# A change to a kernel

A Trainium2 kernel in raw Bass. Each change is traced through the code before it is run; then its result is given, and at the end why.

## The inputs

The reference program's inputs, by name, type and shape:

~~~text
L0_attn_x: float32 [4, 1024, 256]
L0_attn_W_kvd: float32 [256, 64]
L0_attn_b_kvd: float32 [64]
L0_attn_W_ku: float32 [64, 2048]
L0_attn_b_ku: float32 [2048]
L0_attn_W_vu: float32 [64, 2048]
L0_attn_b_vu: float32 [2048]
L0_attn_W_kr: float32 [64, 1024]
L0_attn_b_kr: float32 [1024]
L0_attn_W_qd: float32 [256, 192]
L0_attn_b_qd: float32 [192]
L0_attn_W_qu: float32 [192, 2048]
L0_attn_b_qu: float32 [2048]
L0_attn_W_qr: float32 [192, 1024]
L0_attn_b_qr: float32 [1024]
L0_attn_W_o: float32 [2048, 256]
L0_attn_b_o: float32 [256]
L0_ffn_weight: float32 [256, 256]
L0_ffn_bias: float32 [256]
~~~

## The kernel

This version passes the check below. Parts that the changes do not touch are left out, as marked.

~~~python
from contextlib import ExitStack
import numpy as np
import concourse.bass as bass
from concourse import mybir
F32 = mybir.dt.float32
F32R = mybir.dt.float32r
BF16 = mybir.dt.bfloat16
ACT = mybir.ActivationFunctionType
ALU = mybir.AluOpType
AX = mybir.AxisListType
ds = bass.ds
P = 128
NB, SEQ, HID = 4, 1024, 256
NH, HD, RD = 16, 128, 64
KVC, QC = 64, 192
NT = SEQ // P
HALF = SEQ // 2
PAIRS = NH // 2
SCALE = float(np.float32(1.0 / np.sqrt(HD + RD)))
EPS = 1e-5
MASKED = 1.0e30
LONG_SHORT = tuple((NT - 1 - n, n) for n in range(NT // 2))
BLOCKS = len(LONG_SHORT)
SCORE_ITEMS = 4
GROUPS = 5
assert all((long + 2) // 2 + (short + 2) // 2 == GROUPS for long, short in LONG_SHORT)
ROPE_K, QUERY_X, QUERY_Y = range(3)
PROJ_ITEMS = 3
PROJECTED_AFTER = {(0, 1): ROPE_K, (0, 3): QUERY_X, (1, 1): QUERY_Y}
LN_STEPS = 9
PHASE_ITEMS = 8
ROPE_OPS, HI_OPS = 10, 4
STEP_ITEMS = BLOCKS * SCORE_ITEMS + PROJ_ITEMS
BATCH_ITEMS = PHASE_ITEMS + PAIRS * STEP_ITEMS
assert BATCH_ITEMS % 2 == 0
WQ = 2 * 2 * P
WK = P
WP_COLS = 2 * WQ + 2 * WK
WV_COLS = 2 * 2 * HID
def build(nc, x, W_kvd, b_kvd, W_ku, b_ku, W_vu, b_vu, W_kr, b_kr, W_qd, b_qd, W_qu, b_qu, W_qr, b_qr,
          W_o, b_o, W_ffn, b_ffn, cos_t, sin_t, out):
    wp_dram = nc.dram_tensor("wp_scratch", (PAIRS, P, WP_COLS), F32R).ap()
    wv_dram = nc.dram_tensor("wv_scratch", (PAIRS, P, WV_COLS), F32R).ap()
    with ExitStack() as ctx:
        def sb(name, shape, dt=F32):
            return ctx.enter_context(nc.sbuf_tensor(name, shape, dt))
        T = dict(
            ident=sb("ident", [P, P]),
            ident_bf=sb("ident_bf", [P, P], BF16),
            mask_bf=sb("mask_bf", [P, P], BF16),
            cos_k=sb("cos_k", [P, SEQ]), sin_k=sb("sin_k", [P, SEQ]),
            scale_x=sb("scale_x", [P, SEQ]), scale_y=sb("scale_y", [P, SEQ]), sin_q=sb("sin_q", [P, SEQ]),
            w_down=sb("w_down", [P, 2, QC + KVC]), b_down=sb("b_down", [P, 2]),
            ffn_t=sb("ffn_t", [P, 2, HID]),
            bias_out=sb("bias_out", [P, HID]),
            bias_p=sb("bias_p", [P, PAIRS, 3]),
            wc=sb("wc", [P, 2, NH]), c0=sb("c0", [P, NH]),
# ... lines 58 to 61 left out
def prepare(nc, T, W_kvd, b_kvd, W_ku, b_ku, W_vu, b_vu, W_kr, b_kr, W_qd, b_qd, W_qu, b_qu, W_qr, b_qr,
            W_o, b_o, W_ffn, b_ffn, cos_t, sin_t, wp_dram, wv_dram):
    with ExitStack() as ctx:
        ctx.enter_context(nc.allow_non_contiguous_dma(reason="biases as columns: a few thousand elements, once"))
        def sb(name, shape, dt=F32):
            return ctx.enter_context(nc.sbuf_tensor(name, shape, dt))
        def sem(name):
            return ctx.enter_context(nc.semaphore(name))
        ident, ident_bf, mask_bf = T["ident"], T["ident_bf"], T["mask_bf"]
        bias_p, wc, c0 = T["bias_p"], T["wc"], T["c0"]
        qu = sb("qu", [P, 2, 2 * HD])
        ku = sb("ku", [P, 2 * HD])
        vu = sb("vu", [P, 2 * HD])
        wo = sb("wo", [P, 2, HID])
        qr = sb("qr", [P, 2, 2 * RD])
        kr = sb("kr", [P, 2 * RD])
        cols = sb("cols", [P, 3, 2])
        turned = sb("turned", [P, 2, 4 * P])
        bvu_wide = sb("bvu_wide", [P, 2, P])
        bprod = sb("bprod", [P, 2])
        ones = sb("ones", [P, P])
        wq_full = sb("wq_full", [P, 2, 2, P])
        wk_full = sb("wk_full", [P, P])
        wv_full = sb("wv_full", [P, 2, HID])
        wp_parts = sb("wp_parts", [P, WP_COLS], F32R)
        wv_parts = sb("wv_parts", [P, 2, 2, HID], F32R)
        ffn = sb("ffn", [P, 2, HID])
        alpha = sb("alpha", [P, 2])
        ffn_bin = sb("ffn_bin", [P, 2, HID])
        b_rows = sb("b_rows", [P, 2, HID])
        turn_ps = ctx.enter_context(nc.psum_tensor("turn_ps", [P, 2, 4 * P], F32))
        fold_ps = ctx.enter_context(nc.psum_tensor("fold_ps", [P, 2, 512], F32))
        bias_ps = ctx.enter_context(nc.psum_tensor("bias_ps", [P, 512], F32))
        ffn_ps = ctx.enter_context(nc.psum_tensor("ffn_ps", [P, 512], F32))
        const_loaded = sem("const_loaded")
        pair_loaded = sem("pair_loaded")
        ident_made = sem("ident_made")
        turned_ps_full = sem("turned_ps_full")
        turned_ready = sem("turned_ready")
        fold_full = sem("fold_full")
        wide_ready = sem("wide_ready")
        rope_cols = sem("rope_cols")
        wq_ready = sem("wq_ready")
        hi_ready = sem("hi_ready")
        parts_ready = sem("parts_ready")
        parts_stored = sem("parts_stored")
        ffn_step = sem("ffn_step")
        ffn_turned = sem("ffn_turned")
        dve_step = sem("dve_step")
        CONST_DMAS = 2 + 2 + 3 + 2 + 1 + 4
        PAIR_DMAS = 3 + 2 + 2 + 1 + 3 + 2 + 3
        block = ctx.enter_context(nc.Block())
        def halves(i):
            return slice(64 * i, 64 * i + 64)
        @block.sync
        def _(sp):
            with sp.Fori(0, PAIRS) as p:
                sp.wait_ge(parts_ready, p * 6)
                two_heads = ds(p * (2 * HD), 2 * HD)
                sp.dma_start(qu[:, 0, :], W_qu[0:P, two_heads]).then_inc(pair_loaded, 16)
                sp.dma_start(wo[:, :, :], W_o[ds(p * (2 * HD), 2 * HD), :].rearrange("(h p) n -> p h n", p=P)).then_inc(pair_loaded, 16)
                sp.dma_start(qr[:, 0, :], W_qr[0:P, ds(p * (2 * RD), 2 * RD)]).then_inc(pair_loaded, 16)
                for i in range(2):
                    sp.dma_start(qu[halves(i), 1, :], W_qu[P:QC, two_heads]).then_inc(pair_loaded, 16)
                    sp.dma_start(ku[halves(i), :], W_ku[:, two_heads]).then_inc(pair_loaded, 16)
                    sp.dma_start(vu[halves(i), :], W_vu[:, two_heads]).then_inc(pair_loaded, 16)
                    sp.dma_start(qr[halves(i), 1, :], W_qr[P:QC, ds(p * (2 * RD), 2 * RD)]).then_inc(pair_loaded, 16)
                    sp.dma_start(kr[halves(i), :], W_kr[:, ds(p * (2 * RD), 2 * RD)]).then_inc(pair_loaded, 16)
                for i, b in enumerate((b_qu, b_ku, b_vu)):
                    sp.dma_start(cols[:, i, :], b[ds(p * (2 * HD), 2 * HD)].rearrange("(h p) -> p h", p=P)).then_inc(pair_loaded, 16)
        @block.gpsimd
        def _(pool):
            def load(to, source):
                pool.dma_start(to, source).then_inc(const_loaded, 16)
            load(T["cos_k"][:, :], cos_t)
            load(T["sin_k"][:, :], sin_t)
            load(T["w_down"][:, :, 0:QC], W_qd.rearrange("(c p) n -> p c n", p=P))
            load(T["w_down"][:, :, QC:QC + KVC], W_kvd.rearrange("(c p) n -> p c n", p=P))
            column = lambda b: b.rearrange("(p a) -> p a", a=1)
            load(T["b_down"][:, 0:1], column(b_qd[0:P]))
            load(T["b_down"][0:64, 1:2], column(b_qd[P:QC]))
            load(T["b_down"][64:P, 1:2], column(b_kvd))
            load(b_rows[:, 0, :], b_o.partition_broadcast(P))
            load(b_rows[:, 1, :], b_ffn.partition_broadcast(P))
            load(ffn[:, :, :], W_ffn.rearrange("(c p) n -> p c n", p=P))
            bq = b_qr.rearrange("(p h d) -> h d p", h=2, d=RD)
            bk = b_kr.rearrange("(p h d) -> h d p", h=2, d=RD)
            for rows, head in ((slice(64, P), 0), (slice(0, 64), 1)):
                load(bias_p[rows, :, ROPE_K], bk[head])
                load(bias_p[rows, :, QUERY_X + head], bq[head])
            pool.memset(ident[:, :], 0.0).then_inc(ident_made, 1)
            pool.memset(mask_bf[:, :], 0.0).then_inc(ident_made, 1)
            pool.memset(ones[:, :], 1.0).then_inc(ident_made, 1)
            pool.wait_ge(ident_made, 3)
            pool.affine_select(out=ident[:, :], in_=ident[:, :], compare_op=ALU.not_equal, fill=1.0, base=0,
                               pattern=[[-1, P]], channel_multiplier=1).then_inc(ident_made, 1)
            pool.affine_select(out=mask_bf[:, :], in_=mask_bf[:, :], compare_op=ALU.is_ge, fill=MASKED, base=0,
                               pattern=[[-1, P]], channel_multiplier=1).then_inc(ident_made, 1)
            pool.wait_ge(ident_made, 5)
            pool.tensor_copy(ident_bf[:, :], ident[:, :]).then_inc(ident_made, 1)
        @block.tensor
        def _(pe):
            pe.wait_ge(ident_made, 6)
            with pe.Fori(0, PAIRS) as p:
                pe.wait_ge(pair_loaded, p * (16 * PAIR_DMAS) + 16 * PAIR_DMAS)
                for h in range(2):
                    pe.transpose(turn_ps[:, h, 0:P], qu[:, 0, h * P:(h + 1) * P], ident[:, :])
                    pe.transpose(turn_ps[:, h, P:2 * P], qu[:, 1, h * P:(h + 1) * P], ident[:, :])
                    pe.transpose(turn_ps[:, h, 2 * P:3 * P], ku[:, h * P:(h + 1) * P], ident[:, :])
                    pe.transpose(turn_ps[:, h, 3 * P:4 * P], vu[:, h * P:(h + 1) * P], ident[:, :]).then_inc(turned_ps_full, 1)
                pe.wait_ge(wide_ready, p * 2 + 2)
                pe.wait_ge(parts_ready, p * 6)
                for h in range(2):
                    pe.wait_ge(turned_ready, p * 2 + h + 1)
                    w = turned[:, h, :]
                    qa, qb, kk, vv = (w[:, i * P:(i + 1) * P] for i in range(4))
                    f = fold_ps[:, h, :]
                    pe.matmul(f[:, 0:64], qa, kk[:, 0:64], start=True, stop=True)
                    pe.matmul(f[:, 64:128], qb, kk[:, 0:64], start=True, stop=True)
                    pe.matmul(f[:, 128:129], qa, cols[:, 1, h:h + 1], start=True, stop=True)
                    pe.matmul(f[:, 129:130], qb, cols[:, 1, h:h + 1], start=True, stop=True)
                    pe.matmul(f[:, 130:131], kk, cols[:, 0, h:h + 1], start=True, stop=True)
                    pe.matmul(f[:, 131:132], ones[:, :], bprod[:, h:h + 1], start=True, stop=True)
                    pe.matmul(f[:, 256:512], vv, wo[:, h, :], start=True, stop=True).then_inc(fold_full, 1)
                for h in range(2):
                    mm = pe.matmul(bias_ps[:, 0:HID], bvu_wide[:, h, :], wo[:, h, :], start=(h == 0), stop=(h == 1))
                mm.then_inc(fold_full, 1)
            pe.wait_ge(ffn_step, 6)
            for o in range(2):
                for i in range(2):
                    mm = pe.transpose(ffn_ps[:, i * HID + o * P:i * HID + (o + 1) * P], ffn_bin[:, o, i * P:(i + 1) * P], ident[:, :])
            mm.then_inc(ffn_turned, 1)
        @block.scalar
        def _(act):
            with act.Fori(0, PAIRS) as p:
                for h in range(2):
                    act.wait_ge(turned_ps_full, p * 2 + h + 1)
                    act.activation(turned[:, h, :], turn_ps[:, h, :], ACT.Identity).then_inc(turned_ready, 1)
                act.wait_ge(parts_ready, p * 6)
                act.activation(wq_full[:, 0, :, 64:P], qr[:, :, 0:RD], ACT.Identity)
                act.activation(wq_full[:, 1, :, 0:64], qr[:, :, RD:2 * RD], ACT.Identity)
                act.activation(wk_full[:, 64:P], kr[:, 0:RD], ACT.Identity)
                act.activation(wk_full[:, 0:64], kr[:, RD:2 * RD], ACT.Identity).then_inc(rope_cols, 1)
                act.wait_ge(wq_ready, p * 2 + 2)
                act.wait_ge(rope_cols, p + 1)
                act.wait_ge(parts_stored, p * 32)
                act.activation(wp_parts[:, 0:WQ], wq_flat(wq_full), ACT.Identity).then_inc(hi_ready, 1)
                act.activation(wp_parts[:, 2 * WQ:2 * WQ + WK], wk_full[:, :], ACT.Identity).then_inc(hi_ready, 1)
                act.activation(wv_parts[:, :, 0, :], wv_full[:, :, :], ACT.Identity).then_inc(hi_ready, 1)
                act.wait_ge(hi_ready, p * 3 + 3)
                act.wait_ge(parts_ready, p * 6 + 6)
                act.dma_start(wp_dram[ds(p, 1)].rearrange("a p c -> p (a c)").bitcast(F32), wp_parts[:, :].bitcast(F32)).then_inc(parts_stored, 16)
                act.dma_start(wv_dram[ds(p, 1)].rearrange("a p c -> p (a c)").bitcast(F32),
                              wv_parts[:, :, :, :].rearrange("p a b c -> p (a b c)").bitcast(F32)).then_inc(parts_stored, 16)
            act.wait_ge(parts_stored, PAIRS * 32)
        @block.vector
        def _(dve):
            dve.wait_ge(const_loaded, 16 * CONST_DMAS)
            dve.tensor_reduce(alpha[:, :], ffn[:, :, :], AX.X, ALU.add, apply_absolute_value=True).then_inc(ffn_step, 1)
            dve.tensor_scalar(ffn_bin[:, :, :], ffn[:, :, :], 0.0, 2.0, ALU.is_ge, ALU.mult).then_inc(ffn_step, 1)
            dve.wait_ge(ffn_step, 2)
            dve.tensor_scalar(alpha[:, :], alpha[:, :], 1.0 / HID, None, ALU.mult).then_inc(ffn_step, 1)
            dve.wait_ge(ffn_step, 3)
            for o in range(2):
                last = dve.tensor_scalar(ffn_bin[:, o, :], ffn_bin[:, o, :], 1.0, alpha[:, o:o + 1], ALU.subtract, ALU.mult)
            last.then_inc(ffn_step, 1)
            dve.wait_ge(ffn_step, 4)
            dve.tensor_tensor(ffn_bin[:, :, :], ffn_bin[:, :, :], ffn[:, :, :], ALU.subtract).then_inc(ffn_step, 1)
            dve.wait_ge(ffn_step, 5)
            dve.tensor_tensor(ffn_bin[:, :, :], ffn_bin[:, :, :], ffn[:, :, :], ALU.add).then_inc(ffn_step, 1)
            for scale_t, content, rope in ((T["scale_x"], slice(0, 64), slice(64, P)), (T["scale_y"], slice(64, P), slice(0, 64))):
                dve.memset(scale_t[content, :], -SCALE)
                dve.tensor_scalar(scale_t[rope, :], T["cos_k"][rope, :], -SCALE, None, ALU.mult)
            dve.tensor_scalar(T["sin_q"][:, :], T["sin_k"][:, :], -SCALE, None, ALU.mult)
            dve.tensor_tensor(T["bias_out"][:, :], b_rows[:, 0, :], b_rows[:, 1, :], ALU.add).then_inc(dve_step, 1)
            with dve.Fori(0, PAIRS) as p:
                dve.wait_ge(pair_loaded, p * (16 * PAIR_DMAS) + 16 * PAIR_DMAS)
                dve.tensor_copy(bvu_wide[:, :, :], cols[:, 2, :].unsqueeze(2).to_broadcast([P, 2, P])).then_inc(wide_ready, 1)
                dve.tensor_tensor(bprod[:, :], cols[:, 0, :], cols[:, 1, :], ALU.mult).then_inc(wide_ready, 1)
                dve.wait_ge(rope_cols, p + 1)
                for h in range(2):
                    dve.wait_ge(fold_full, p * 3 + h + 1)
                    f = fold_ps[:, h, :]
                    to = 64 * h
                    dve.tensor_copy(wq_full[:, h, :, to:to + 64], f[:, 0:128].rearrange("p (b c) -> p b c", b=2))
                    dve.tensor_copy(bias_p[to:to + 64, ds(p, 1), QUERY_X + h], f[to:to + 64, 130:131])
                    dve.tensor_scalar(wc[:, :, ds(p * 2 + h, 1)], f[:, 128:130].rearrange("p (b c) -> p b c", b=2), SCALE, None, ALU.mult)
                    dve.tensor_scalar(c0[:, ds(p * 2 + h, 1)], f[:, 131:132], SCALE, None, ALU.mult)
                    dve.tensor_copy(wv_full[:, h, :], f[:, 256:512]).then_inc(wq_ready, 1)
                dve.wait_ge(fold_full, p * 3 + 3)
                dve.wait_ge(dve_step, p + 1)
                dve.tensor_tensor(T["bias_out"][:, :], bias_ps[:, 0:HID], T["bias_out"][:, :], ALU.add).then_inc(dve_step, 1)
                dve.wait_ge(hi_ready, p * 3 + 3)
                hi = wp_parts[:, :].bitcast(F32)
                dve.tensor_tensor(wp_parts[:, WQ:2 * WQ], wq_flat(wq_full), hi[:, 0:WQ], ALU.subtract).then_inc(parts_ready, 2)
                dve.tensor_tensor(wp_parts[:, 2 * WQ + WK:], wk_full[:, :], hi[:, 2 * WQ:2 * WQ + WK], ALU.subtract).then_inc(parts_ready, 2)
                dve.tensor_tensor(wv_parts[:, :, 1, :], wv_full[:, :, :], wv_parts[:, :, 0, :].bitcast(F32), ALU.subtract).then_inc(parts_ready, 2)
            dve.wait_ge(ffn_turned, 1)
            dve.tensor_copy(T["ffn_t"][:, :, :].rearrange("p a c -> p (a c)"), ffn_ps[:, :]).then_inc(ffn_step, 1)
def wq_flat(w):
    return w[:, :, :, :].rearrange("p a b c -> p (a b c)")
def layer(nc, T, x, wp_dram, wv_dram, out):
    with ExitStack() as ctx:
        def sb(name, shape, dt=F32):
            return ctx.enter_context(nc.sbuf_tensor(name, shape, dt))
        def sem(name):
            return ctx.enter_context(nc.semaphore(name))
        ident, ident_bf, mask_bf = T["ident"], T["ident_bf"], T["mask_bf"]
        w_down, b_down, bias_p = T["w_down"], T["b_down"], T["bias_p"]
# ... lines 271 to 286 left out
        swapped, k_rope, q_x, q_y = (sb(n, [P, SEQ]) for n in ("swapped", "k_rope", "q_x", "q_y"))
# ... lines 288 to 294 left out
        ring = [ctx.enter_context(nc.psum_tensor(f"ring{i}", [P, SEQ], F32)) for i in range(2)]
        turn = [ctx.enter_context(nc.psum_tensor(f"turn{i}", [P, 512], F32)) for i in range(2)]
        u_ps = ctx.enter_context(nc.psum_tensor("u_ps", [P, 512], F32))
        o_ps = ctx.enter_context(nc.psum_tensor("o_ps", [P, 2, HID], F32))
# ... lines 299 to 306 left out
        swap_done, rope_step, hi_step, k_lo_ready = sem("swap_done"), sem("rope_step"), sem("hi_step"), sem("k_lo_ready")
        min_ready = sem("min_ready")
        exp_ready = sem("exp_ready")
        turn_full, turned_hi, turned_ready = sem("turn_full"), sem("turned_hi"), sem("turned_ready")
# ... lines 311 to 313 left out
        SPREAD_DMAS = 4 + 8
        SWAP_DMAS = 4
        def projected(n, x, last):
            return None if last and n >= BLOCKS else PROJECTED_AFTER.get((n % BLOCKS, x))
# ... lines 318 to 325 left out
        RING_ITEMS = {last: ring_items(last) for last in (False, True)}
        def item_of(n, x, last):
            return RING_ITEMS[last].index((n, x))
        def item_of_projection(step, k, last):
            return RING_ITEMS[last].index((step, k, None))
        def groups_of(n):
            return [(w, qt, kt, min(2, qt + 1 - kt)) for w, qt in enumerate(LONG_SHORT[n % BLOCKS])
                    for kt in range(0, qt + 1, 2)]
        def probs_of(n, w, h):
            long, short = LONG_SHORT[n % BLOCKS]
            return probs[n % 2][h][:, (long + 1) * P * w:][:, 0:((long, short)[w] + 1) * P]
        class At:
            def __init__(self, b, j):
                self.item = b * BATCH_ITEMS + j * (2 * STEP_ITEMS) + FIRST
                self.step = b * PAIRS + j * 2
                self.pair = j * 2
                self.block = b * (PAIRS * BLOCKS) + j * (2 * BLOCKS)
        FIRST = PHASE_ITEMS + PROJ_ITEMS
        def slot_of(i):
            return (FIRST + i) % 2
        @block.sync
        def _(sp):
            def swap(evacuations, m, which):
                sp.wait_ge(evacuated, evacuations)
                if which == 1:
                    sp.wait_ge(rope_step, m * ROPE_OPS + 3)
                for rows, source in ((0, k_rope if which == 0 else q_y), (64, k_rope if which == 0 else q_x)):
                    for a, b in ((rows, rows + 32), (rows + 32, rows)):
                        sp.dma_start(swapped[a:a + 32, :], source[b:b + 32, :]).then_inc(swap_done, 16)
            def load_wp(pair, projected):
                sp.wait_ge(ring_full, projected)
                sp.dma_start(wp[:, :].bitcast(F32), wp_dram[ds(pair, 1)].rearrange("a p c -> p (a c)").bitcast(F32)).then_inc(wp_loaded, 16)
            def load_wv(pair, slot, blocks_done):
                sp.wait_ge(acc_ready, blocks_done * 2)
                sp.dma_start(wv[slot][:, :, :, :].rearrange("p a b c -> p (a b c)").bitcast(F32),
                             wv_dram[ds(pair, 1)].rearrange("a p c -> p (a c)").bitcast(F32)).then_inc(wv_loaded, 16)
            def step(at, slot, last=False):
                m = at.step + slot + 1
                swap(m * PROJ_ITEMS + 1, m, 0)
                swap(m * PROJ_ITEMS + PROJ_ITEMS, m, 1)
                if not last:
                    load_wp(at.pair + slot + 2, at.item + slot * STEP_ITEMS + item_of_projection(0, QUERY_Y, False) + 1)
                load_wv(at.pair + slot + 1, 1 - slot, at.block + slot * BLOCKS)
            with sp.Fori(0, NB) as b:
                at = At(b, 0)
                load_wp(0, b * BATCH_ITEMS + 1)
                load_wv(0, 0, at.block)
                sp.wait_ge(down_hi, b * 2 + 2)
                sp.wait_ge(down_lo, b * 2 + 2)
                for rows, part in ((slice(0, 64), qb_kv_hi), (slice(64, P), qb_kv_lo)):
                    sp.dma_start(qb_stack[rows, :].bitcast(F32), part[0:64, :].bitcast(F32)).then_inc(spread, 16)
                    sp.dma_start(kv_stack[rows, :].bitcast(F32), part[64:P, :].bitcast(F32)).then_inc(spread, 16)
                for s in range(2):
                    for keys, part in ((k_hi[s], qb_kv_hi), (k_lo[s], qb_kv_lo)):
                        sp.dma_start(keys[0][0:64, :].bitcast(F32), part[64:P, :].bitcast(F32)).then_inc(spread, 16)
                        sp.dma_start(keys[1][64:P, :].bitcast(F32), part[64:P, :].bitcast(F32)).then_inc(spread, 16)
                m = b * PAIRS
                swap(m * PROJ_ITEMS + 1, m, 0)
                swap(m * PROJ_ITEMS + PROJ_ITEMS, m, 1)
                load_wp(1, b * BATCH_ITEMS + FIRST)
                with sp.Fori(0, PAIRS // 2 - 1) as j:
                    step(At(b, j), 0)
                    step(At(b, j), 1)
                step(At(b, PAIRS // 2 - 1), 0, last=True)
                sp.wait_ge(acc_ready, (at.block + PAIRS * BLOCKS) * 2)
                sp.dma_start(out[ds(b, 1)].rearrange("a (t p) d -> p (a t) d", p=P), acc[:, :, :]).then_inc(stored, 16)
            sp.wait_ge(stored, 16 * NB)
        @block.gpsimd
        def _(pool):
            def rope(b, k, slot):
                m = b * PAIRS + k
                done = [m * ROPE_OPS]
                def step(to, a, b, op, *waits):
                    pool.wait_ge(rope_step, done[0])
                    for semaphore, value in waits:
                        pool.wait_ge(semaphore, value)
                    pool.tensor_tensor(to, a, b, op).then_inc(rope_step, 1)
                    done[0] = done[0] + 1
                swaps = m * (32 * SWAP_DMAS)
                all_ = (slice(None), slice(None))
                step(k_rope[all_], k_rope[all_], T["cos_k"][all_], ALU.mult, (swap_done, swaps + 16 * SWAP_DMAS))
                step(swapped[all_], swapped[all_], T["sin_k"][all_], ALU.mult)
                step(k_rope[all_], k_rope[all_], swapped[all_], ALU.add)
                step(q_x[all_], q_x[all_], T["scale_x"][all_], ALU.mult, (swap_done, swaps + 32 * SWAP_DMAS))
                step(q_y[all_], q_y[all_], T["scale_y"][all_], ALU.mult)
                step(swapped[all_], swapped[all_], T["sin_q"][all_], ALU.mult)
                for q, rows in ((q_x, slice(64, P)), (q_y, slice(0, 64))):
                    step(q[rows, :], q[rows, :], swapped[rows, :], ALU.add)
                for h, q in ((0, q_x), (1, q_y)):
                    step(q_lo[slot][h][all_], q[all_], q_hi[slot][h][:, :].bitcast(F32), ALU.subtract,
                         (hi_step, m * HI_OPS + 3 + h))
            with pool.Fori(0, NB) as b:
                pool.wait_ge(x_free, b * 2)
                pool.dma_start(x_sb[:, :, :], x[ds(b, 1)].rearrange("a (t p) d -> p (a t) d", p=P)).then_inc(x_loaded, 16)
                pool.wait_ge(xn_ready, b + 1)
                for t in range(NT):
                    pool.tensor_tensor(x_sb[:, t, :], x_sb[:, t, :], T["bias_out"][:, :], ALU.add).then_inc(residual_ready, 1)
                rope(b, 0, 0)
                with pool.Fori(0, PAIRS // 2 - 1) as j:
                    rope(b, j * 2 + 1, 1)
                    rope(b, j * 2 + 2, 0)
                rope(b, PAIRS - 1, 1)
        @block.scalar
        def _(act):
            def evacuate(k, pair, item, slot_ring):
                act.wait_ge(ring_full, item + 1)
                act.activation((k_rope, q_x, q_y)[k][:, :], ring[slot_ring][:, :], ACT.Identity,
                               bias=bias_p[:, ds(pair, 1), k]).then_inc(evacuated, 1)
            def high_keys(m, slot):
                act.wait_ge(rope_step, m * ROPE_OPS + 3)
                for h, rows in ((1, slice(0, 64)), (0, slice(64, P))):
                    act.activation(k_hi[slot][h][rows, :], k_rope[rows, :], ACT.Identity).then_inc(hi_step, 1)
            def high_queries(m, h, slot):
                act.wait_ge(rope_step, m * ROPE_OPS + 7 + h)
                act.activation(q_hi[slot][h][:, :], (q_x, q_y)[h][:, :], ACT.Identity).then_inc(hi_step, 1)
            def exponent(at, n, x):
                h, w = divmod(x, 2)
# ... lines 443 to 447 left out
            def turned_high(at, n, g):
                width, r = groups_of(n)[g][3] * 2 * P, n * GROUPS + g
                act.wait_ge(turn_full, (at.block + n) * GROUPS + g + 1)
                act.activation(probs_hi[:, r % 4, 0:width], turn[r % 2][:, 0:width], ACT.Identity).then_inc(turned_hi, 1)
            def u_high(at, n, w):
                act.wait_ge(u_full, (at.block + n) * 2 + w + 1)
                act.activation(u_hi[w][:, :], u_ps[:, 0:2 * P], ACT.Identity).then_inc(u_hi_ready, 1)
            def double_step(at, first=False, last=False):
                for n in range(2 * BLOCKS + (1 if last else 0)):
# ... lines 457 to 523 left out
            def turned_low(at, n, g):
                width, r = groups_of(n)[g][3] * 2 * P, n * GROUPS + g
                dve.wait_ge(turned_hi, (at.block + n) * GROUPS + g + 1)
                dve.tensor_tensor(probs_lo[:, r % 4, 0:width], turn[r % 2][:, 0:width],
                                  probs_hi[:, r % 4, 0:width].bitcast(F32), ALU.subtract).then_inc(turned_ready, 1)
            def u_low(at, n, w):
                dve.wait_ge(u_hi_ready, (at.block + n) * 2 + w + 1)
                dve.tensor_tensor(u_lo[w][:, :], u_ps[:, 0:2 * P], u_hi[w][:, :].bitcast(F32), ALU.subtract).then_inc(u_ready, 1)
# ... lines 532 to 542 left out
            def low_keys(m, slot):
                for h, rows in ((1, slice(0, 64)), (0, slice(64, P))):
                    dve.wait_ge(hi_step, m * HI_OPS + 2 - h)
                    dve.tensor_tensor(k_lo[slot][h][rows, :], k_rope[rows, :], k_hi[slot][h][rows, :].bitcast(F32),
                                      ALU.subtract).then_inc(k_lo_ready, 1)
# ... lines 548 to 731 left out
            def head_ready(step, h):
                pe.wait_ge(rope_step, step * ROPE_OPS + ROPE_OPS - 1 + h)
                pe.wait_ge(hi_step, step * HI_OPS + HI_OPS - 1 + h)
                pe.wait_ge(k_lo_ready, step * 2 + 2)
# ... lines 736 to 818 left out
_INS = ["L0_attn_x", "L0_attn_W_kvd", "L0_attn_b_kvd", "L0_attn_W_ku", "L0_attn_b_ku", "L0_attn_W_vu", "L0_attn_b_vu",
# ... lines 820 to 825 left out
    cos, sin = np.cos(angle), np.sin(angle)
    return np.concatenate([cos] * 4, 0), np.concatenate([-sin, sin, -sin, sin], 0)
def kernel(**inputs):
# ... lines 829 to 832 left out
    cos_t, sin_t = rope_tables()
    given = [(name, inputs[name]) for name in _INS] + [("cos", cos_t), ("sin", sin_t)]
    for name, a in given:
        a = np.ascontiguousarray(a)
        arrays[f"in_{name}"] = a
        args.append(nc.dram_tensor(f"in_{name}", a.shape, mybir.dt.from_np(a.dtype), kind="ExternalInput").ap())
    out = nc.dram_tensor("out_0", (NB, SEQ, HID), F32, kind="ExternalOutput").ap()
# ... lines 840 to 843 left out
~~~

## The check

Each version is built for the chip and then run in the instruction-level simulator with its race detector on. The run must end, and the outputs must be finite and agree with the reference within bounds. A version can fail by a data race, a semaphore race, a deadlock, NaN or inf, wrong values, a read of memory that it has not written, or a refusal by the build. The simulator fills memory that was never written with NaN and refuses most reads of bytes that still belong to an earlier tile.

## Change 1, to the kernel above

~~~diff
--- before.py
+++ after.py
@@ -48,8 +48,7 @@
             ident=sb("ident", [P, P]),
             ident_bf=sb("ident_bf", [P, P], BF16),
             mask_bf=sb("mask_bf", [P, P], BF16),
-            cos_k=sb("cos_k", [P, SEQ]), sin_k=sb("sin_k", [P, SEQ]),
-            scale_x=sb("scale_x", [P, SEQ]), scale_y=sb("scale_y", [P, SEQ]), sin_q=sb("sin_q", [P, SEQ]),
+            cos=sb("cos", [P, SEQ]), sin=sb("sin", [P, SEQ]),
             w_down=sb("w_down", [P, 2, QC + KVC]), b_down=sb("b_down", [P, 2]),
             ffn_t=sb("ffn_t", [P, 2, HID]),
             bias_out=sb("bias_out", [P, HID]),
@@ -69,86 +68,73 @@
             return ctx.enter_context(nc.semaphore(name))
         ident, ident_bf, mask_bf = T["ident"], T["ident_bf"], T["mask_bf"]
         bias_p, wc, c0 = T["bias_p"], T["wc"], T["c0"]
-        qu = sb("qu", [P, 2, 2 * HD])
-        ku = sb("ku", [P, 2 * HD])
-        vu = sb("vu", [P, 2 * HD])
-        wo = sb("wo", [P, 2, HID])
-        qr = sb("qr", [P, 2, 2 * RD])
-        kr = sb("kr", [P, 2 * RD])
-        cols = sb("cols", [P, 3, 2])
-        turned = sb("turned", [P, 2, 4 * P])
-        bvu_wide = sb("bvu_wide", [P, 2, P])
-        bprod = sb("bprod", [P, 2])
+        wo = sb("wo", [P, NH, HID])
+        qr = sb("qr", [P, 2, NH * RD])
+        kr = sb("kr", [P, NH * RD])
+        cols = sb("cols", [P, 3, NH])
+        bvu_wide = sb("bvu_wide", [P, NH, P])
+        bprod = sb("bprod", [P, NH])
         ones = sb("ones", [P, P])
-        wq_full = sb("wq_full", [P, 2, 2, P])
-        wk_full = sb("wk_full", [P, P])
-        wv_full = sb("wv_full", [P, 2, HID])
-        wp_parts = sb("wp_parts", [P, WP_COLS], F32R)
-        wv_parts = sb("wv_parts", [P, 2, 2, HID], F32R)
+        qu_a, qu_b = sb("qu_a", [P, 4 * HD]), sb("qu_b", [64, 4 * HD])
+        ku, vu = sb("ku", [64, 4 * HD]), sb("vu", [64, 4 * HD])
+        QA, QB, VU, KU = (slice(i * P, (i + 1) * P) for i in range(4))
+        KU_BKU = slice(3 * P + 64, 4 * P + 1)
+        turned = [sb(f"turned{i}", [P, 2, 4 * P + 1]) for i in range(2)]
+        wq_full = [sb(f"wq_full{i}", [P, 2, 2, P]) for i in range(2)]
+        wk_full = [sb(f"wk_full{i}", [P, P]) for i in range(2)]
+        wv_full = [sb(f"wv_full{i}", [P, 2, HID]) for i in range(2)]
+        wp_parts = [sb(f"wp_parts{i}", [P, WP_COLS], F32R) for i in range(2)]
+        wv_parts = [sb(f"wv_parts{i}", [P, 2, 2, HID], F32R) for i in range(2)]
         ffn = sb("ffn", [P, 2, HID])
         alpha = sb("alpha", [P, 2])
         ffn_bin = sb("ffn_bin", [P, 2, HID])
         b_rows = sb("b_rows", [P, 2, HID])
-        turn_ps = ctx.enter_context(nc.psum_tensor("turn_ps", [P, 2, 4 * P], F32))
+        turn_ps = [ctx.enter_context(nc.psum_tensor(f"turn_ps{i}", [P, 2, 4 * P], F32)) for i in range(2)]
         fold_ps = ctx.enter_context(nc.psum_tensor("fold_ps", [P, 2, 512], F32))
         bias_ps = ctx.enter_context(nc.psum_tensor("bias_ps", [P, 512], F32))
         ffn_ps = ctx.enter_context(nc.psum_tensor("ffn_ps", [P, 512], F32))
-        const_loaded = sem("const_loaded")
-        pair_loaded = sem("pair_loaded")
+        const_loaded, whole_loaded, turn_loaded = sem("const_loaded"), sem("whole_loaded"), sem("turn_loaded")
         ident_made = sem("ident_made")
-        turned_ps_full = sem("turned_ps_full")
-        turned_ready = sem("turned_ready")
+        wide_ready = sem("wide_ready")
+        turned_ps_full, turned_ready = sem("turned_ps_full"), sem("turned_ready")
         fold_full = sem("fold_full")
-        wide_ready = sem("wide_ready")
         rope_cols = sem("rope_cols")
-        wq_ready = sem("wq_ready")
-        hi_ready = sem("hi_ready")
-        parts_ready = sem("parts_ready")
-        parts_stored = sem("parts_stored")
-        ffn_step = sem("ffn_step")
-        ffn_turned = sem("ffn_turned")
-        dve_step = sem("dve_step")
+        folded = sem("folded")
+        hi_ready, lo_ready = sem("hi_ready"), sem("lo_ready")
+        parts_stored = [sem(f"parts_stored{i}") for i in range(2)]
+        ffn_step, ffn_turned = sem("ffn_step"), sem("ffn_turned")
+        bias_step = sem("bias_step")
         CONST_DMAS = 2 + 2 + 3 + 2 + 1 + 4
-        PAIR_DMAS = 3 + 2 + 2 + 1 + 3 + 2 + 3
+        WHOLE_DMAS = 3 + 3 + 2 + 1
+        TURN_DMAS = 4
+        TURNS = PAIRS // 2
+        AHEAD = 2
         block = ctx.enter_context(nc.Block())
-        def halves(i):
-            return slice(64 * i, 64 * i + 64)
         @block.sync
         def _(sp):
-            with sp.Fori(0, PAIRS) as p:
-                sp.wait_ge(parts_ready, p * 6)
-                two_heads = ds(p * (2 * HD), 2 * HD)
-                sp.dma_start(qu[:, 0, :], W_qu[0:P, two_heads]).then_inc(pair_loaded, 16)
-                sp.dma_start(wo[:, :, :], W_o[ds(p * (2 * HD), 2 * HD), :].rearrange("(h p) n -> p h n", p=P)).then_inc(pair_loaded, 16)
-                sp.dma_start(qr[:, 0, :], W_qr[0:P, ds(p * (2 * RD), 2 * RD)]).then_inc(pair_loaded, 16)
+            def load(turn):
+                heads = ds(turn * (4 * HD), 4 * HD)
+                for to, source in ((qu_a, W_qu[0:P, heads]), (qu_b, W_qu[P:QC, heads]), (ku, W_ku[:, heads]), (vu, W_vu[:, heads])):
+                    sp.dma_start(to[:, :], source).then_inc(turn_loaded, 16)
+            def store(p, i):
+                sp.wait_ge(lo_ready, p * 3 + (3 + 3 * AHEAD))
+                sp.dma_start(wp_dram[ds(p, 1)].rearrange("a p c -> p (a c)").bitcast(F32), wp_parts[i][:, :].bitcast(F32)).then_inc(parts_stored[i], 16)
+                sp.dma_start(wv_dram[ds(p, 1)].rearrange("a p c -> p (a c)").bitcast(F32),
+                             wv_parts[i][:, :, :, :].rearrange("p a b c -> p (a b c)").bitcast(F32)).then_inc(parts_stored[i], 16)
+            for i in range(2):
+                sp.sem_inc(parts_stored[i], 32)
+            load(0)
+            with sp.Fori(1, TURNS) as g:
+                sp.wait_ge(turned_ps_full, g * 4)
+                load(g)
                 for i in range(2):
-                    sp.dma_start(qu[halves(i), 1, :], W_qu[P:QC, two_heads]).then_inc(pair_loaded, 16)
-                    sp.dma_start(ku[halves(i), :], W_ku[:, two_heads]).then_inc(pair_loaded, 16)
-                    sp.dma_start(vu[halves(i), :], W_vu[:, two_heads]).then_inc(pair_loaded, 16)
-                    sp.dma_start(qr[halves(i), 1, :], W_qr[P:QC, ds(p * (2 * RD), 2 * RD)]).then_inc(pair_loaded, 16)
-                    sp.dma_start(kr[halves(i), :], W_kr[:, ds(p * (2 * RD), 2 * RD)]).then_inc(pair_loaded, 16)
-                for i, b in enumerate((b_qu, b_ku, b_vu)):
-                    sp.dma_start(cols[:, i, :], b[ds(p * (2 * HD), 2 * HD)].rearrange("(h p) -> p h", p=P)).then_inc(pair_loaded, 16)
+                    store(g * 2 + (i - 2), i)
+            for i in range(2):
+                store(PAIRS - 2 + i, i)
+            for i in range(2):
+                sp.wait_ge(parts_stored[i], 32 * (TURNS + 1))
         @block.gpsimd
         def _(pool):
-            def load(to, source):
-                pool.dma_start(to, source).then_inc(const_loaded, 16)
-            load(T["cos_k"][:, :], cos_t)
-            load(T["sin_k"][:, :], sin_t)
-            load(T["w_down"][:, :, 0:QC], W_qd.rearrange("(c p) n -> p c n", p=P))
-            load(T["w_down"][:, :, QC:QC + KVC], W_kvd.rearrange("(c p) n -> p c n", p=P))
-            column = lambda b: b.rearrange("(p a) -> p a", a=1)
-            load(T["b_down"][:, 0:1], column(b_qd[0:P]))
-            load(T["b_down"][0:64, 1:2], column(b_qd[P:QC]))
-            load(T["b_down"][64:P, 1:2], column(b_kvd))
-            load(b_rows[:, 0, :], b_o.partition_broadcast(P))
-            load(b_rows[:, 1, :], b_ffn.partition_broadcast(P))
-            load(ffn[:, :, :], W_ffn.rearrange("(c p) n -> p c n", p=P))
-            bq = b_qr.rearrange("(p h d) -> h d p", h=2, d=RD)
-            bk = b_kr.rearrange("(p h d) -> h d p", h=2, d=RD)
-            for rows, head in ((slice(64, P), 0), (slice(0, 64), 1)):
-                load(bias_p[rows, :, ROPE_K], bk[head])
-                load(bias_p[rows, :, QUERY_X + head], bq[head])
             pool.memset(ident[:, :], 0.0).then_inc(ident_made, 1)
             pool.memset(mask_bf[:, :], 0.0).then_inc(ident_made, 1)
             pool.memset(ones[:, :], 1.0).then_inc(ident_made, 1)
@@ -159,33 +145,59 @@
                                pattern=[[-1, P]], channel_multiplier=1).then_inc(ident_made, 1)
             pool.wait_ge(ident_made, 5)
             pool.tensor_copy(ident_bf[:, :], ident[:, :]).then_inc(ident_made, 1)
+            def load(to, source):
+                pool.dma_start(to, source).then_inc(const_loaded, 16)
+            load(b_rows[:, 0, :], b_o.partition_broadcast(P))
+            load(b_rows[:, 1, :], b_ffn.partition_broadcast(P))
+            load(ffn[:, :, :], W_ffn.rearrange("(c p) n -> p c n", p=P))
+            bq = b_qr.rearrange("(p h d) -> h d p", h=2, d=RD)
+            bk = b_kr.rearrange("(p h d) -> h d p", h=2, d=RD)
+            for rows, head in ((slice(64, P), 0), (slice(0, 64), 1)):
+                load(bias_p[rows, :, ROPE_K], bk[head])
+                load(bias_p[rows, :, QUERY_X + head], bq[head])
+            load(T["cos"][:, :], cos_t)
+            load(T["sin"][:, :], sin_t)
+            load(T["w_down"][:, :, 0:QC], W_qd.rearrange("(c p) n -> p c n", p=P))
+            load(T["w_down"][:, :, QC:QC + KVC], W_kvd.rearrange("(c p) n -> p c n", p=P))
+            column = lambda b: b.rearrange("(p a) -> p a", a=1)
+            load(T["b_down"][:, 0:1], column(b_qd[0:P]))
+            load(T["b_down"][0:64, 1:2], column(b_qd[P:QC]))
+            load(T["b_down"][64:P, 1:2], column(b_kvd))
         @block.tensor
         def _(pe):
-            pe.wait_ge(ident_made, 6)
-            with pe.Fori(0, PAIRS) as p:
-                pe.wait_ge(pair_loaded, p * (16 * PAIR_DMAS) + 16 * PAIR_DMAS)
+            def turn(i, g):
                 for h in range(2):
-                    pe.transpose(turn_ps[:, h, 0:P], qu[:, 0, h * P:(h + 1) * P], ident[:, :])
-                    pe.transpose(turn_ps[:, h, P:2 * P], qu[:, 1, h * P:(h + 1) * P], ident[:, :])
-                    pe.transpose(turn_ps[:, h, 2 * P:3 * P], ku[:, h * P:(h + 1) * P], ident[:, :])
-                    pe.transpose(turn_ps[:, h, 3 * P:4 * P], vu[:, h * P:(h + 1) * P], ident[:, :]).then_inc(turned_ps_full, 1)
-                pe.wait_ge(wide_ready, p * 2 + 2)
-                pe.wait_ge(parts_ready, p * 6)
+                    columns = slice((i * 2 + h) * HD, (i * 2 + h + 1) * HD)
+                    to = turn_ps[i][:, h, :]
+                    if h == 0 and i == 0:
+                        pe.wait_ge(turn_loaded, g * (16 * TURN_DMAS) + 16 * TURN_DMAS)
+                    pe.transpose(to[:, QA], qu_a[:, columns], ident[:, :])
+                    for half in range(2):
+                        for where, raw in ((QB, qu_b), (VU, vu), (KU, ku)):
+                            mm = pe.transpose(to[:, where][:, half * 64:half * 64 + 64], raw[:, columns], ident[0:64, 0:64])
+                    mm.then_inc(turned_ps_full, 1)
+            def fold(i, p):
                 for h in range(2):
                     pe.wait_ge(turned_ready, p * 2 + h + 1)
-                    w = turned[:, h, :]
-                    qa, qb, kk, vv = (w[:, i * P:(i + 1) * P] for i in range(4))
-                    f = fold_ps[:, h, :]
-                    pe.matmul(f[:, 0:64], qa, kk[:, 0:64], start=True, stop=True)
-                    pe.matmul(f[:, 64:128], qb, kk[:, 0:64], start=True, stop=True)
-                    pe.matmul(f[:, 128:129], qa, cols[:, 1, h:h + 1], start=True, stop=True)
-                    pe.matmul(f[:, 129:130], qb, cols[:, 1, h:h + 1], start=True, stop=True)
-                    pe.matmul(f[:, 130:131], kk, cols[:, 0, h:h + 1], start=True, stop=True)
-                    pe.matmul(f[:, 131:132], ones[:, :], bprod[:, h:h + 1], start=True, stop=True)
-                    pe.matmul(f[:, 256:512], vv, wo[:, h, :], start=True, stop=True).then_inc(fold_full, 1)
-                for h in range(2):
-                    mm = pe.matmul(bias_ps[:, 0:HID], bvu_wide[:, h, :], wo[:, h, :], start=(h == 0), stop=(h == 1))
-                mm.then_inc(fold_full, 1)
+                    pe.wait_ge(folded, p * 2 + (h - 1 + 2 * AHEAD))
+                    w, f = turned[i][:, h, :], fold_ps[:, h, :]
+                    pe.matmul(f[:, 0:65], w[:, QA], w[:, KU_BKU], start=True, stop=True)
+                    pe.matmul(f[:, 65:130], w[:, QB], w[:, KU_BKU], start=True, stop=True)
+                    pe.matmul(f[:, 130:131], w[:, KU], cols[:, 0, ds(p * 2 + h, 1)], start=True, stop=True)
+                    pe.matmul(f[:, 131:132], ones[:, :], bprod[:, ds(p * 2 + h, 1)], start=True, stop=True)
+                    pe.matmul(f[:, 256:512], w[:, VU], wo[:, ds(p * 2 + h, 1), :].rearrange("p a c -> p (a c)"),
+                              start=True, stop=True).then_inc(fold_full, 1)
+            pe.wait_ge(ident_made, 6)
+            with pe.Fori(0, TURNS) as g:
+                turn(0, g)
+                turn(1, g)
+                pe.wait_ge(whole_loaded, 16 * WHOLE_DMAS)
+                pe.wait_ge(wide_ready, 2)
+                fold(0, g * 2)
+                fold(1, g * 2 + 1)
+            for h in range(NH):
+                mm = pe.matmul(bias_ps[:, 0:HID], bvu_wide[:, h, :], wo[:, h, :], start=(h == 0), stop=(h == NH - 1))
+            mm.then_inc(fold_full, 1)
             pe.wait_ge(ffn_step, 6)
             for o in range(2):
                 for i in range(2):
@@ -193,29 +205,67 @@
             mm.then_inc(ffn_turned, 1)
         @block.scalar
         def _(act):
-            with act.Fori(0, PAIRS) as p:
-                for h in range(2):
-                    act.wait_ge(turned_ps_full, p * 2 + h + 1)
-                    act.activation(turned[:, h, :], turn_ps[:, h, :], ACT.Identity).then_inc(turned_ready, 1)
-                act.wait_ge(parts_ready, p * 6)
-                act.activation(wq_full[:, 0, :, 64:P], qr[:, :, 0:RD], ACT.Identity)
-                act.activation(wq_full[:, 1, :, 0:64], qr[:, :, RD:2 * RD], ACT.Identity)
-                act.activation(wk_full[:, 64:P], kr[:, 0:RD], ACT.Identity)
-                act.activation(wk_full[:, 0:64], kr[:, RD:2 * RD], ACT.Identity).then_inc(rope_cols, 1)
-                act.wait_ge(wq_ready, p * 2 + 2)
-                act.wait_ge(rope_cols, p + 1)
-                act.wait_ge(parts_stored, p * 32)
-                act.activation(wp_parts[:, 0:WQ], wq_flat(wq_full), ACT.Identity).then_inc(hi_ready, 1)
-                act.activation(wp_parts[:, 2 * WQ:2 * WQ + WK], wk_full[:, :], ACT.Identity).then_inc(hi_ready, 1)
-                act.activation(wv_parts[:, :, 0, :], wv_full[:, :, :], ACT.Identity).then_inc(hi_ready, 1)
-                act.wait_ge(hi_ready, p * 3 + 3)
-                act.wait_ge(parts_ready, p * 6 + 6)
-                act.dma_start(wp_dram[ds(p, 1)].rearrange("a p c -> p (a c)").bitcast(F32), wp_parts[:, :].bitcast(F32)).then_inc(parts_stored, 16)
-                act.dma_start(wv_dram[ds(p, 1)].rearrange("a p c -> p (a c)").bitcast(F32),
-                              wv_parts[:, :, :, :].rearrange("p a b c -> p (a b c)").bitcast(F32)).then_inc(parts_stored, 16)
-            act.wait_ge(parts_stored, PAIRS * 32)
+            def load(to, source):
+                act.dma_start(to, source).then_inc(whole_loaded, 16)
+            for i, b in enumerate((b_qu, b_ku, b_vu)):
+                load(cols[:, i, :], b.rearrange("(h p) -> p h", p=P))
+            load(wo[:, :, :], W_o.rearrange("(h p) n -> p h n", p=P))
+            load(qr[:, 0, :], W_qr[0:P, :])
+            for rows in (slice(0, 64), slice(64, P)):
+                load(qr[rows, 1, :], W_qr[P:QC, :])
+                load(kr[rows, :], W_kr)
+            act.wait_ge(whole_loaded, 16 * WHOLE_DMAS)
+            with act.Fori(0, TURNS) as g:
+                for i in range(2):
+                    p = g * 2 + i
+                    for h in range(2):
+                        act.wait_ge(turned_ps_full, p * 2 + h + 1)
+                        act.activation(turned[i][:, h, 4 * P:4 * P + 1], cols[:, 1, ds(p * 2 + h, 1)], ACT.Identity)
+                        act.activation(turned[i][:, h, 0:4 * P], turn_ps[i][:, h, :], ACT.Identity).then_inc(turned_ready, 1)
+                for i in range(2):
+                    p = g * 2 + i
+                    act.wait_ge(lo_ready, p * 3 + (3 * AHEAD - 3))
+                    for h in range(2):
+                        other = slice(64 - 64 * h, P - 64 * h)
+                        columns = ds((p * 2 + h) * RD, RD)
+                        act.activation(wq_full[i][:, h, :, other], qr[:, :, columns], ACT.Identity, scale=-SCALE)
+                        last = act.activation(wk_full[i][:, other], kr[:, columns], ACT.Identity)
+                    last.then_inc(rope_cols, 1)
+                for i in range(2):
+                    p = g * 2 + i
+                    act.wait_ge(folded, p * 2 + (2 + 2 * AHEAD))
+                    act.wait_ge(rope_cols, p + 1)
+                    act.wait_ge(parts_stored[i], g * 32 + 32)
+                    act.activation(wp_parts[i][:, 0:WQ], wq_flat(wq_full[i]), ACT.Identity).then_inc(hi_ready, 1)
+                    act.activation(wp_parts[i][:, 2 * WQ:2 * WQ + WK], wk_full[i][:, :], ACT.Identity).then_inc(hi_ready, 1)
+                    act.activation(wv_parts[i][:, :, 0, :], wv_full[i][:, :, :], ACT.Identity).then_inc(hi_ready, 1)
         @block.vector
         def _(dve):
+            dve.sem_inc(folded, 2 * AHEAD)
+            dve.sem_inc(lo_ready, 3 * AHEAD)
+            dve.wait_ge(whole_loaded, 16 * WHOLE_DMAS)
+            dve.tensor_tensor(bprod[:, :], cols[:, 0, :], cols[:, 1, :], ALU.mult).then_inc(wide_ready, 1)
+            dve.tensor_copy(bvu_wide[:, :, :], cols[:, 2, :].unsqueeze(2).to_broadcast([P, NH, P])).then_inc(wide_ready, 1)
+            with dve.Fori(0, TURNS) as g:
+                for i in range(2):
+                    p = g * 2 + i
+                    dve.wait_ge(rope_cols, p + 1)
+                    for h in range(2):
+                        dve.wait_ge(fold_full, p * 2 + h + 1)
+                        f, to = fold_ps[:, h, :], slice(64 * h, 64 * h + 64)
+                        chunks = f[:, 0:130].rearrange("p (b c) -> p b c", b=2)
+                        dve.tensor_scalar(wq_full[i][:, h, :, to], chunks[:, :, 0:64], -SCALE, None, ALU.mult)
+                        dve.tensor_scalar(bias_p[to, ds(p, 1), QUERY_X + h], f[to, 130:131], -SCALE, None, ALU.mult)
+                        dve.tensor_scalar(wc[:, :, ds(p * 2 + h, 1)], chunks[:, :, 64:65], SCALE, None, ALU.mult)
+                        dve.tensor_scalar(c0[:, ds(p * 2 + h, 1)], f[:, 131:132], SCALE, None, ALU.mult)
+                        dve.tensor_copy(wv_full[i][:, h, :], f[:, 256:512]).then_inc(folded, 1)
+                for i in range(2):
+                    p = g * 2 + i
+                    dve.wait_ge(hi_ready, p * 3 + 3)
+                    hi = wp_parts[i][:, :].bitcast(F32)
+                    dve.tensor_tensor(wp_parts[i][:, WQ:2 * WQ], wq_flat(wq_full[i]), hi[:, 0:WQ], ALU.subtract).then_inc(lo_ready, 1)
+                    dve.tensor_tensor(wp_parts[i][:, 2 * WQ + WK:], wk_full[i][:, :], hi[:, 2 * WQ:2 * WQ + WK], ALU.subtract).then_inc(lo_ready, 1)
+                    dve.tensor_tensor(wv_parts[i][:, :, 1, :], wv_full[i][:, :, :], wv_parts[i][:, :, 0, :].bitcast(F32), ALU.subtract).then_inc(lo_ready, 1)
             dve.wait_ge(const_loaded, 16 * CONST_DMAS)
             dve.tensor_reduce(alpha[:, :], ffn[:, :, :], AX.X, ALU.add, apply_absolute_value=True).then_inc(ffn_step, 1)
             dve.tensor_scalar(ffn_bin[:, :, :], ffn[:, :, :], 0.0, 2.0, ALU.is_ge, ALU.mult).then_inc(ffn_step, 1)
@@ -229,33 +279,12 @@
             dve.tensor_tensor(ffn_bin[:, :, :], ffn_bin[:, :, :], ffn[:, :, :], ALU.subtract).then_inc(ffn_step, 1)
             dve.wait_ge(ffn_step, 5)
             dve.tensor_tensor(ffn_bin[:, :, :], ffn_bin[:, :, :], ffn[:, :, :], ALU.add).then_inc(ffn_step, 1)
-            for scale_t, content, rope in ((T["scale_x"], slice(0, 64), slice(64, P)), (T["scale_y"], slice(64, P), slice(0, 64))):
-                dve.memset(scale_t[content, :], -SCALE)
-                dve.tensor_scalar(scale_t[rope, :], T["cos_k"][rope, :], -SCALE, None, ALU.mult)
-            dve.tensor_scalar(T["sin_q"][:, :], T["sin_k"][:, :], -SCALE, None, ALU.mult)
-            dve.tensor_tensor(T["bias_out"][:, :], b_rows[:, 0, :], b_rows[:, 1, :], ALU.add).then_inc(dve_step, 1)
-            with dve.Fori(0, PAIRS) as p:
-                dve.wait_ge(pair_loaded, p * (16 * PAIR_DMAS) + 16 * PAIR_DMAS)
-                dve.tensor_copy(bvu_wide[:, :, :], cols[:, 2, :].unsqueeze(2).to_broadcast([P, 2, P])).then_inc(wide_ready, 1)
-                dve.tensor_tensor(bprod[:, :], cols[:, 0, :], cols[:, 1, :], ALU.mult).then_inc(wide_ready, 1)
-                dve.wait_ge(rope_cols, p + 1)
-                for h in range(2):
-                    dve.wait_ge(fold_full, p * 3 + h + 1)
-                    f = fold_ps[:, h, :]
-                    to = 64 * h
-                    dve.tensor_copy(wq_full[:, h, :, to:to + 64], f[:, 0:128].rearrange("p (b c) -> p b c", b=2))
-                    dve.tensor_copy(bias_p[to:to + 64, ds(p, 1), QUERY_X + h], f[to:to + 64, 130:131])
-                    dve.tensor_scalar(wc[:, :, ds(p * 2 + h, 1)], f[:, 128:130].rearrange("p (b c) -> p b c", b=2), SCALE, None, ALU.mult)
-                    dve.tensor_scalar(c0[:, ds(p * 2 + h, 1)], f[:, 131:132], SCALE, None, ALU.mult)
-                    dve.tensor_copy(wv_full[:, h, :], f[:, 256:512]).then_inc(wq_ready, 1)
-                dve.wait_ge(fold_full, p * 3 + 3)
-                dve.wait_ge(dve_step, p + 1)
-                dve.tensor_tensor(T["bias_out"][:, :], bias_ps[:, 0:HID], T["bias_out"][:, :], ALU.add).then_inc(dve_step, 1)
-                dve.wait_ge(hi_ready, p * 3 + 3)
-                hi = wp_parts[:, :].bitcast(F32)
-                dve.tensor_tensor(wp_parts[:, WQ:2 * WQ], wq_flat(wq_full), hi[:, 0:WQ], ALU.subtract).then_inc(parts_ready, 2)
-                dve.tensor_tensor(wp_parts[:, 2 * WQ + WK:], wk_full[:, :], hi[:, 2 * WQ:2 * WQ + WK], ALU.subtract).then_inc(parts_ready, 2)
-                dve.tensor_tensor(wv_parts[:, :, 1, :], wv_full[:, :, :], wv_parts[:, :, 0, :].bitcast(F32), ALU.subtract).then_inc(parts_ready, 2)
+            for rows, k in ((slice(64, P), QUERY_X), (slice(0, 64), QUERY_Y)):
+                dve.tensor_scalar(bias_p[rows, :, k], bias_p[rows, :, k], -SCALE, None, ALU.mult)
+            dve.tensor_tensor(T["bias_out"][:, :], b_rows[:, 0, :], b_rows[:, 1, :], ALU.add).then_inc(bias_step, 1)
+            dve.wait_ge(fold_full, 2 * PAIRS + 1)
+            dve.wait_ge(bias_step, 1)
+            dve.tensor_tensor(T["bias_out"][:, :], bias_ps[:, 0:HID], T["bias_out"][:, :], ALU.add).then_inc(bias_step, 1)
             dve.wait_ge(ffn_turned, 1)
             dve.tensor_copy(T["ffn_t"][:, :, :].rearrange("p a c -> p (a c)"), ffn_ps[:, :]).then_inc(ffn_step, 1)
 def wq_flat(w):
@@ -403,12 +432,12 @@
                     done[0] = done[0] + 1
                 swaps = m * (32 * SWAP_DMAS)
                 all_ = (slice(None), slice(None))
-                step(k_rope[all_], k_rope[all_], T["cos_k"][all_], ALU.mult, (swap_done, swaps + 16 * SWAP_DMAS))
-                step(swapped[all_], swapped[all_], T["sin_k"][all_], ALU.mult)
+                step(k_rope[all_], k_rope[all_], T["cos"][all_], ALU.mult, (swap_done, swaps + 16 * SWAP_DMAS))
+                step(swapped[all_], swapped[all_], T["sin"][all_], ALU.mult)
                 step(k_rope[all_], k_rope[all_], swapped[all_], ALU.add)
-                step(q_x[all_], q_x[all_], T["scale_x"][all_], ALU.mult, (swap_done, swaps + 32 * SWAP_DMAS))
-                step(q_y[all_], q_y[all_], T["scale_y"][all_], ALU.mult)
-                step(swapped[all_], swapped[all_], T["sin_q"][all_], ALU.mult)
+                step(q_x[64:P, :], q_x[64:P, :], T["cos"][64:P, :], ALU.mult, (swap_done, swaps + 32 * SWAP_DMAS))
+                step(q_y[0:64, :], q_y[0:64, :], T["cos"][0:64, :], ALU.mult)
+                step(swapped[all_], swapped[all_], T["sin"][all_], ALU.mult)
                 for q, rows in ((q_x, slice(64, P)), (q_y, slice(0, 64))):
                     step(q[rows, :], q[rows, :], swapped[rows, :], ALU.add)
                 for h, q in ((0, q_x), (1, q_y)):
~~~

### Trace

1. Hunks in order.
 - `T`: five rope tables become `cos` and `sin`.
 - `prepare` buffers: `wo`, `qr`, `kr`, `cols`, `bvu_wide`, `bprod` hold all 16 heads; `qu_a`, `qu_b`, `ku`, `vu` hold four heads; `turned`, `wq_full`, `wk_full`, `wv_full`, `wp_parts`, `wv_parts`, `turn_ps` are doubled. New semaphores: `whole_loaded`, `turn_loaded`, `folded`, `lo_ready`, `parts_stored[2]`, `bias_step`.
 - sync: loads per turn, stores per pair, seeds on `parts_stored`.
 - gpsimd: memsets first, then the const loads.
 - tensor: `turn`, `fold`, one bias chain of 16 matmuls.
 - scalar: whole loads, three inner loops per turn, `scale=-SCALE`.
 - vector: seeds, fold evacuation, low parts, then the FFN work and bias scaling.
 - `rope`: multiplies only the rope rows by `cos`, and `swapped` by `sin`.

2. Space. PSUM: `turn_ps` 2 x 4096 bytes, `fold_ps` 4096, `bias_ps` 2048, `ffn_ps` 2048: 16384 bytes, exactly the 8 banks. The printed PSUM of `layer` is in its own ExitStack. The new SBUF buffers of `prepare` sum to about 85 KiB, while `T` loses 12 KiB, so SBUF in `prepare` is not near a limit.

3. DMA counts. Whole: 3 `cols`, 1 `wo`, 1 `qr[:,0]`, then 2 x 2, giving 9 = `3 + 3 + 2 + 1`. Const: 2 + 1 + 4 + 2 + 2 + 3 = 14. Turn: 4. All match.

4. Turn loads. Can `load(g)` overwrite `qu_a` under a transpose? SP waits `turned_ps_full >= g*4`; each trip increments four times, on the last transpose of each head, and the TensorE page says matmuls complete in program order. g=1 waits 4, g=3 waits 12. PE waits `turn_loaded` 64, 128, ..., 256, and each load starts only after the previous one was consumed, so counts do not mix.

5. Transposes. `qu_b`, `ku`, `vu` are [64, 128] per head with `ident[0:64, 0:64]`, giving [128, 64], written twice per 128 columns. That duplicates the halves as the two DMAs did before. `ident` is complete at `ident_made` 6.

6. Does `turn(0, g+1)` overwrite `turn_ps[0]` before ACT has read it? The preceding `fold(1, 2g+1)` waited `turned_ready >= 4g+4`, all ACT copies of the trip. Closed. Within a trip, heads and turns lie in different banks, so PE writes and ACT reads never share one.

7. `turned[i]` against fold reads: at trip g+1 ACT first waits `turned_ps_full`, raised by transposes queued behind the folds of trip g. Column 512 is written by its own activation from `cols` after `whole_loaded`; the next activation on that FIFO carries the increment. `KU_BKU` is 448:513, 65 columns: 64 of `ku` and the bias.

8. Fold layout. `f[:, 0:65]` and `f[:, 65:130]` reshape as (2, 65): 0:64 is the fold and 64 the `wc` term. Columns 130, 131 and 256:512 follow, all inside one bank. Do repeated `start=True` flags damage earlier columns? The PSUM page states that bits and not data are cleared, and each of these groups is one matmul.

9. Reuse of `fold_ps`. The wait is `folded >= 2p+h+3`. With the seed of 4, head h of pair p-1 brings it to 4+2(p-1)+h+1 = 2p+h+3. p=0: 3 and 4, met by the seed; p=1: 5 and 6; p=7, h=1: 18. Banks differ by h, so a DVE read of one meets no PE write to it.

10. Seeded `lo_ready` (6). ACT's rope copies wait 3p+3: p=0 needs 3, p=1 needs 6, p=2 needs 9 = 6+3, pair 0 finished. That frees `wq_full[i]` and `wk_full[i]`. DVE's overwrite waits `rope_cols >= p+1`, behind it. `wv_full[i]`: DVE already waited `hi_ready` for pair p-2, ACT's read. Last, p=7: 24 = 6+18.

11. High and low parts. ACT waits `folded >= 2p+6`, pair p's second increment. DVE waits `hi_ready >= 3p+3`. Store waits `lo_ready >= 3p+9`, all three low writes; the high writes are covered through `hi_ready`.

12. `parts_stored[i]`: seed 32, ACT waits 32g+32: 32, 64, 96, 128. SP issues pairs 2g-2 and 2g-1 in trip g, and pairs 6 and 7 after the loop. Final 160 = 32 + 4*32. Can DMA increments meet the first wait instead of the seed? The first store depends through `lo_ready` and `hi_ready` on that wait, so no. The Trainium skill's DMA page says a DMA semaphore must be 0 at first DMA use; here it is 32. The arithmetic counts the seed consistently, yet a check of that rule is a remaining risk.

13. Cycle search for trip g: ACT copies, PE folds, DVE folds for both pairs, ACT highs, DVE lows. ACT's highs need the stores of g-1; SP reaches them after `turned_ps_full >= 4g` and `lo_ready` of g-1, both already produced. ACT's rope copies precede the fold evacuations that need them. No cycle appears. `load(g)` is issued before the stores.

14. The removed early `const_loaded` wait. DVE now writes `bias_p[to, p, QUERY_X + h]` while Pool DMAs into `bias_p` may fly. h=0 writes rows 0:64 of column 1; the DMA for column 1 has rows 64:128. h=1 writes rows 64:128 of column 2; that DMA has rows 0:64. `ROPE_K` is column 0. Bytes are disjoint, though interleaved in a row. The later in-place scaling of the loaded rows follows `const_loaded` 224, and touches rows the loop never wrote.

15. Bias chain. 16 matmuls into `bias_ps`, start on h=0 only; `fold_full` ends at 17 = `2 * PAIRS + 1`. DVE raises `ffn_step` to 6 before waiting for 17, and PE issues the chain before waiting for 6, so neither blocks the other. `bias_step` orders the two `bias_out` writes.

16. Values. `-SCALE` now multiplies content weights, rope weights, content bias (column 130) and loaded rope bias, once each. `wc` and `c0` read unscaled `f` with `+SCALE`, as before. Projected queries arrive scaled, so `cos` and `sin` unscaled give the same products; `swapped` copies scaled rows. `wk_full` stays unscaled.

17. `rope` still makes 3+3+2+2 = 10 steps, so `rope_step` offsets 3, 7+h and the `ROPE_OPS` multiples hold. Content rows are no longer touched by Pool. ACT's read of them follows evacuation, swap DMA and rope steps. Omitted project lines do not alter these counts.

18. Operands. Pool touches no PSUM; each DVE op has at most one PSUM input; `bias_p` rows and `f` rows start in one quadrant. `cos` and `sin` are written by Pool DMAs covered by DVE's `const_loaded`, before `layer` reads them.

19. Forecast: no fault found. The riskiest new access is the rewrite of `wp_parts[i]` against its outgoing store, closed by `act.wait_ge(parts_stored[i], g * 32 + 32)`. What remains is the seeding of a DMA semaphore and the unwaited neighbouring writes into `bias_p`, which are disjoint.

Verdict before the run: it passes the check (chance of passing: 82 in 100).

### Result

The version passed the check.

## Why change 1 passed

A near version failed with a semaphore race:

~~~text
SemaphoreRace: Activation (I-454) waits for semaphore $112 parts_stored >= 96, which can be met by SP (I-95) (incremented it to 80), SP (I-100) (incremented it to 96) and also by SP (I-115) (incremented it to 112), SP (I-120) (incremented it to 128): on hardware the wait may pass after either.
~~~

From that version to this one:

~~~diff
--- before.py
+++ after.py
@@ -102,5 +102,5 @@
         folded = sem("folded")
         hi_ready, lo_ready = sem("hi_ready"), sem("lo_ready")
-        parts_stored = sem("parts_stored")
+        parts_stored = [sem(f"parts_stored{i}") for i in range(2)]
         ffn_step, ffn_turned = sem("ffn_step"), sem("ffn_turned")
         bias_step = sem("bias_step")
@@ -118,19 +118,20 @@
                     sp.dma_start(to[:, :], source).then_inc(turn_loaded, 16)
             def store(p, i):
-                sp.wait_ge(hi_ready, p * 3 + 3)
                 sp.wait_ge(lo_ready, p * 3 + (3 + 3 * AHEAD))
-                sp.dma_start(wp_dram[ds(p, 1)].rearrange("a p c -> p (a c)").bitcast(F32), wp_parts[i][:, :].bitcast(F32)).then_inc(parts_stored, 16)
+                sp.dma_start(wp_dram[ds(p, 1)].rearrange("a p c -> p (a c)").bitcast(F32), wp_parts[i][:, :].bitcast(F32)).then_inc(parts_stored[i], 16)
                 sp.dma_start(wv_dram[ds(p, 1)].rearrange("a p c -> p (a c)").bitcast(F32),
-                             wv_parts[i][:, :, :, :].rearrange("p a b c -> p (a b c)").bitcast(F32)).then_inc(parts_stored, 16)
-            sp.sem_inc(parts_stored, 32 * AHEAD)
+                             wv_parts[i][:, :, :, :].rearrange("p a b c -> p (a b c)").bitcast(F32)).then_inc(parts_stored[i], 16)
+            for i in range(2):
+                sp.sem_inc(parts_stored[i], 32)
             load(0)
-            with sp.Fori(0, TURNS - 1) as g:
-                sp.wait_ge(turned_ps_full, g * 4 + 4)
-                load(g + 1)
+            with sp.Fori(1, TURNS) as g:
+                sp.wait_ge(turned_ps_full, g * 4)
+                load(g)
                 for i in range(2):
-                    store(g * 2 + i, i)
+                    store(g * 2 + (i - 2), i)
             for i in range(2):
                 store(PAIRS - 2 + i, i)
-            sp.wait_ge(parts_stored, (PAIRS + AHEAD) * 32)
+            for i in range(2):
+                sp.wait_ge(parts_stored[i], 32 * (TURNS + 1))
         @block.gpsimd
         def _(pool):
@@ -235,5 +236,5 @@
                     act.wait_ge(folded, p * 2 + (2 + 2 * AHEAD))
                     act.wait_ge(rope_cols, p + 1)
-                    act.wait_ge(parts_stored, p * 32 + (32 * AHEAD - 32))
+                    act.wait_ge(parts_stored[i], g * 32 + 32)
                     act.activation(wp_parts[i][:, 0:WQ], wq_flat(wq_full[i]), ACT.Identity).then_inc(hi_ready, 1)
                     act.activation(wp_parts[i][:, 2 * WQ:2 * WQ + WK], wk_full[i][:, :], ACT.Identity).then_inc(hi_ready, 1)
~~~

The easiest place to break is ACT's rewrite of `wp_parts[i]` and `wv_parts[i]` while the store issued two pairs earlier still reads them. In the near version one `parts_stored`, seeded with 64, counted both slots. For pair 2 ACT waited `p * 32 + (32 * AHEAD - 32)` = 96. By the message, SP's I-95 and I-100 bring it to 80 and 96, I-115 and I-120 to 112 and 128; likely these are the stores of pairs 0 and 1. Nothing holds pair 1's stores back until ACT has waited for pair 0's or until pair 0's have completed, so pair 1's increments can fill pair 0's count. The rule comes from the message; the DMA page says the same: one semaphore per in-flight slot.

Now `parts_stored[0]` is seeded with 32, and `act.wait_ge(parts_stored[i], g * 32 + 32)` asks for 64 at g=1: exactly the seed and pair 0's two DMAs. Its next increments come from pair 2, whose `store` waits `lo_ready` >= 15. That count needs DVE's low parts, which wait for `hi_ready`, which ACT raises only after the wait in question. Slot 1 runs the same way, and the last waits ask for 32 * 5 = 160. The dropped `hi_ready` wait in `store` was redundant: DVE already waited for it.

The trace in hindsight. Step 12 decided it, and step 19 names the right line. But step 12 tests only the first wait, 32, against the seed; the near version's race sits at a later one, and for 64, 96 and 128 the trace gives values without asking which other increments could meet them. The ordering needed is in steps 11 and 13.

Step 17 is false: "Content rows are no longer touched by Pool". Pool still reads them in `step(q_lo[slot][h][all_], q[all_], ...)`; it only stops writing them.

Step 18's order before `layer` rests on `build`, partly left out. The pass settles the seeding and the `bias_p` writes for the checker only. The DMA page wants 0 at first DMA use and mentions read-modify-write below 512 B; on a chip both stay open, not run.

To carry over. When stores from two alternating buffers are in flight together, check for every wait, not just the first, that no later transfer can raise the same semaphore before that wait passes, unless it is ordered after the increments that the wait counts; one semaphore per buffer does it if the next store on that buffer follows the wait.
